# A change to a kernel

A Trainium2 kernel in raw Bass. Each change is traced through the code before it is run; then its result is given, and at the end why.

## The inputs

From the reference program:

~~~python
kernel_name = 'mk_seq_postln_d1_jaxref_r4_5f08f1'
~~~

The reference program's inputs, by name, type and shape:

~~~text
L0_attn_x: float32 [2, 2048, 256]
L0_attn_w_in: float32 [256, 1288]
L0_attn_conv_w: float32 [768, 4]
L0_attn_conv_b: float32 [768]
L0_attn_dt_bias: float32 [8]
L0_attn_a_log: float32 [8]
L0_attn_d_skip: float32 [8]
L0_attn_norm_w: float32 [512]
L0_attn_w_out: float32 [512, 256]
L0_attn_w_fc: float32 [256, 1024]
L0_attn_w_proj: float32 [1024, 256]
L0_ffn_w1_w: float32 [1024, 256]
L0_ffn_w1_s: float32 [1024]
L0_ffn_w2_w: float32 [1024, 256]
L0_ffn_w2_s: float32 [1024]
L0_ffn_h1_w: float32 [1024, 1024]
L0_ffn_h1_s: float32 [1024]
L0_ffn_h2_w: float32 [1024, 1024]
L0_ffn_h2_s: float32 [1024]
L0_ffn_w3_w: float32 [256, 1024]
L0_ffn_w3_s: float32 [256]
~~~

## The kernel

This version passes the check below. Parts that the changes do not touch are left out, as marked.

~~~python
from contextlib import ExitStack
import concourse.bass as bass
from concourse import mybir
F32 = mybir.dt.float32
F32R = mybir.dt.float32r
I32 = mybir.dt.int32
ALU = mybir.AluOpType
ACT = mybir.ActivationFunctionType
AX = mybir.AxisListType
P = 128
TILE = 512
CH = TILE // P
D = 256
KD = D // P
# ... lines 15 to 18 left out
CONV = INNER + 2 * P
MC = CONV // P
# ... lines 21 to 23 left out
HID = 4 * D
# ... lines 25 to 31 left out
C_ACT = ["cums"] + [f"{n}{c}" for c in range(CH) for n in ("xt", "dlo", "dhi")]
M_ACT = [f"fc{j}" for j in range(KH)]
FM_ACT = F_ACT[:7] + [n for c in range(CH) for n in (f"fc{c}", f"z{c}")] + M_ACT[CH:]
# ... lines 35 to 41 left out
CF_DVE = C_DVE[:_at] + F_DVE + C_DVE[_at:]
M_DVE = [f"yT{CH - 1}", f"wo{CH - 1}", "hT0", "hT1"]
FIRST = (F_ACT, F_DVE, F_DVE)
HI = lambda order: [n for n in order if "T" in n]
LOOP = (C_ACT + FM_ACT, CF_DVE + M_DVE, HI(CF_DVE + M_DVE))
LAST = (C_ACT + M_ACT, C_DVE + M_DVE, HI(C_DVE + M_DVE))
ACT_BANKS, DVE_BANKS = 2, 3
assert len(LOOP[0]) % ACT_BANKS == 0 and len(LOOP[1]) % DVE_BANKS == 0
B_ACT_BANKS, B_DVE_BANKS = 4, 2
NBA, NBD = 3 * KH, KD + KH
FFN_COLS = {"w1": (0, KD, HID), "w2": (KD * HID, KD, HID), "h1": (2 * KD * HID, KH, HID),
            "h2": ((2 * KD + KH) * HID, KH, HID), "w3": ((2 * KD + 2 * KH) * HID, KH, D)}
FFN_WORDS = (2 * KD + 2 * KH) * HID + KH * D
CHECKS = 4
class Where:
    def __init__(self, orders, i):
        self.orders = orders
        self.base = [0 if orders is FIRST else len(f) + len(o) * i for f, o in zip(FIRST, LOOP)]
        self.first = [0 if orders is FIRST else len(f) for f in FIRST]
    def act(self, name):
        return self.base[0] + self.orders[0].index(name)
    def dve(self, name):
        return self.base[1] + self.orders[1].index(name)
    def hi(self, name):
        return self.base[2] + self.orders[2].index(name)
    def act_bank(self, name):
        return (self.first[0] + self.orders[0].index(name)) % ACT_BANKS
    def dve_bank(self, name):
        return ACT_BANKS + (self.first[1] + self.orders[1].index(name)) % DVE_BANKS
# ... lines 71 to 73 left out
def post_ln_block(nc, x, w_in, conv_w, conv_b, dt_bias, a_log, d_skip, norm_w, w_out, w_fc, w_proj,
                  w_ffn, s1, s2, sh1, sh2, s3, out, seq_len):
    N = x.shape[0]
    TILES = N // TILE
    SEQ_TILES = seq_len // TILE
    PIECE = FFN_WORDS // TILES
    LOW = PIECE // CHECKS
    assert PIECE * TILES == FFN_WORDS and LOW * CHECKS == PIECE and KH * D <= PIECE
    ctx = ExitStack()
    with ctx:
        def sb(name, shape, dt=F32, into=ctx):
            return into.enter_context(nc.sbuf_tensor(name, shape, dt))
        def sem(name):
            return ctx.enter_context(nc.semaphore(name))
        class Steps:
            def __init__(self, eng, s, base):
                self.eng, self.s, self.base, self.n = eng, s, base, 0
            def mark(self, ins):
                self.n += 1
                ins.then_inc(self.s, 1)
                return self.n
            def wait(self, n):
                self.eng.wait_ge(self.s, self.base + n)
            def link(self, ins):
                self.wait(self.mark(ins))
        def layer_norm_stats(step, src, bn, mv, eps):
# ... lines 100 to 103 left out
            step.mark(tt(mv[:, 0, :], bn[:, :, 1], bn[:, :, 4], ALU.add))
            step.mark(tt(mv[:, 2, :], bn[:, :, 1], bn[:, :, 4], ALU.subtract))
            step.link(tt(mv[:, 1, :], bn[:, :, 2], bn[:, :, 5], ALU.add))
            step.mark(ts(mv[:, 0, :], mv[:, 0, :], 0.5, None, ALU.mult))
            step.mark(tt(mv[:, 2, :], mv[:, 2, :], mv[:, 2, :], ALU.mult))
            step.link(ts(mv[:, 1, :], mv[:, 1, :], 1.0 / D, eps, ALU.mult, ALU.add))
            return nc.vector.scalar_tensor_tensor(out=mv[:, 1, :], in0=mv[:, 2, :], scalar=0.25,
                                                  in1=mv[:, 1, :], op0=ALU.mult, op1=ALU.add)
        STAT_STEPS = CH + 6
        rows = lambda ap, at: (ap.rearrange("n f -> (n f)")[bass.ds(at, TILE * D)]
                               .rearrange("(c p f) -> p c f", p=P, f=D))
        banks = [ctx.enter_context(nc.psum_tensor(f"bank{i}", [P, 512], F32)) for i in range(8)]
        raw = nc.dram_tensor("ffn_raw", (P, FFN_WORDS), F32, kind="Internal").ap()
        x1_dram = nc.dram_tensor("x1_rows", (N, D), F32, kind="Internal").ap()
        ident, ones = sb("ident", [P, P]), sb("ones", [P, P])
        eps = sb("eps", [P, 4])
        lowsum = sb("lowsum", [P, TILES * CHECKS])
# ... lines 121 to 128 left out
        A = lambda name, shape, dt=F32: sb(name, shape, dt, a_ctx)
        tri_le = A("tri_le", [P, P])
        tri_gt = A("tri_gt", [P, P])
        keep = A("keep", [P, TILES], I32)
        w_in_hi, w_in_lo = A("w_in_hi", [P, KD, PROJ], F32R), A("w_in_lo", [P, KD, PROJ], F32R)
        w_out_hi, w_out_lo = A("w_out_hi", [P, KI, D], F32R), A("w_out_lo", [P, KI, D], F32R)
        w_fc_hi, w_fc_lo = A("w_fc_hi", [P, KD, HID], F32R), A("w_fc_lo", [P, KD, HID], F32R)
        w_pj_hi, w_pj_lo = A("w_pj_hi", [P, KH, D], F32R), A("w_pj_lo", [P, KH, D], F32R)
        conv_w_sb, conv_b_sb = A("conv_w_sb", [P, MC, TAPS]), A("conv_b_sb", [P, MC])
        dt_bias_b, neg_a, dskip_b = A("dt_bias_b", [P, HEADS]), A("neg_a", [P, HEADS]), A("dskip_b", [P, HEADS])
        norm_w_sb, a_log_b = A("norm_w_sb", [P, KI]), A("a_log_b", [P, HEADS])
        x_in, x_res = A("x_in", [P, CH, D]), A("x_res", [P, CH, D])
        junk = A("junk", [P, INNER])
        xn = A("xn", [P, CH, D])
        xnT_hi, xnT_lo = A("xnT_hi", [P, KD, TILE], F32R), A("xnT_lo", [P, KD, TILE], F32R)
        xp = A("xp", [P, MC, HALO + TILE])
        xc = A("xc", [P, MC, TILE])
        z_s = A("z_s", [P, CH, INNER])
        dtT = A("dtT", [P, TILE])
# ... lines 148 to 152 left out
        bn, mv, rsv = A("bn", [P, CH, 6]), A("mv", [P, 3, CH]), A("rsv", [P, CH])
# ... lines 154 to 157 left out
        S = A("S", [P, 2, INNER])
        tmp = A("tmp", [P, INNER])
        yT_hi, yT_lo = A("yT_hi", [P, KI, P], F32R), A("yT_lo", [P, KI, P], F32R)
        h = A("h", [P, CH, D])
        hT_hi, hT_lo = A("hT_hi", [P, KD, TILE], F32R), A("hT_lo", [P, KD, TILE], F32R)
        MB = 3
        m_fc = A("m_fc", [P, 2, TILE])
        m_hi, m_lo = A("m_hi", [P, MB, TILE], F32R), A("m_lo", [P, MB, TILE], F32R)
        x1 = A("x1", [P, CH, D])
        chk = A("chk", [P, PIECE])
        st_bank = banks[5]
        pj_banks = banks[6:8]
        staged = [(xp[:].rearrange("p m n -> p (m n)")[:, 0:KD * PROJ], w_in_hi, w_in_lo, w_in),
                  (x1[:].rearrange("p c n -> p (c n)"), w_out_hi, w_out_lo, w_out),
                  (E[:].rearrange("p b h n -> p (b h n)"), w_fc_hi, w_fc_lo, w_fc),
                  (chk[:, 0:KH * D], w_pj_hi, w_pj_lo, w_proj)]
        flat3 = lambda ap: ap[:].rearrange("p k n -> p (k n)")
        s_x = sem("x_loaded")
        s_xres = sem("x_kept")
# ... lines 177 to 180 left out
        s_di = sem("dve_item_ready")
        s_dd = sem("dve_item_drained")
        s_hi = sem("activation_hi_ready")
        s_dtl = sem("dt_log_ready")
        s_dtv = sem("dt_biased")
        s_a = sem("a_ready")
        s_cv = sem("conv_ready")
        s_xc = sem("xc_ready")
        s_halo = sem("halo_kept")
        s_start = sem("halo_and_state_cleared")
        s_ra = sem("masked_a_ready")
        s_M = sem("decayed_scores_ready")
        s_u = sem("u_ready")
        s_sdec = sem("state_decayed")
        s_si = sem("state_item_ready")
        s_sup = sem("state_updated")
        s_y = sem("y_ready")
        s_rsy = sem("y_rstd_ready")
        s_r2h = sem("h_rstd_ready")
        s_m = sem("m_ready")
        s_mh = sem("m_hi_ready")
        s_ml = sem("m_lo_ready")
        s_mld = sem("m_lo_ready_by_dve")
        s_dtt = sem("dt_turned")
        s_pj = sem("proj_ready")
# ... lines 206 to 211 stand in the diff
        s_raw = sem("ffn_piece_stored")
        s_low = sem("low_bits_ready")
        s_sum = sem("low_bits_summed")
        s_as = sem("act_step")
        s_ds = sem("dve_step")
        def m_split(eng, i, j):
            if j < CH:
                eng.wait_ge(s_ml, CH * i + j + 1)
            else:
                eng.wait_ge(s_mld, (KH - CH) * i + j - CH + 1)
        MASKS = 12
        with nc.Block() as block:
            @block.sync
            def _(sp):
                def load_x(t, at):
                    ge(sp, s_xres, t)
                    sp.dma_start(x_in[:], rows(x, at)).then_inc(s_x, 16)
                def load_piece(i, at):
                    ge(sp, s_sum, CHECKS * i)
                    sp.dma_start(chk[:], w_ffn[:, bass.ds(at, PIECE)]).then_inc(s_chk, 16)
                def store_piece(i, at):
                    sp.wait_ge(s_chk, 16 * i + 16)
                    sp.dma_start(raw[:, bass.ds(at, PIECE)], chk[:]).then_inc(s_raw, 16)
                def store_x1(i, at):
                    sp.wait_ge(s_x1, CH * i + CH)
                    sp.dma_start(rows(x1_dram, at), x1[:]).then_inc(s_x1o, 16)
                sp.sem_inc(s_x1o, 1)
                load_x(0, 0)
                for (dst, hi, lo, src), s in zip(staged, s_stage):
                    sp.dma_start(dst.rearrange("p (k n) -> p k n", n=src.shape[1]),
                                 src.rearrange("(k p) n -> p k n", p=P)).then_inc(s, 16)
                    if s is s_stage[0]:
                        for dst, src in ((a_log_b, a_log.partition_broadcast(P)),
                                         (dt_bias_b, dt_bias.partition_broadcast(P)),
                                         (dskip_b, d_skip.partition_broadcast(P)),
                                         (norm_w_sb, norm_w), (conv_w_sb, conv_w), (conv_b_sb, conv_b)):
                            sp.dma_start(dst[:], src).then_inc(s_params, 16)
# ... lines 249 to 261 stand in the diff
            @block.tensor
            def _(pe):
                def three(o, hi, lo, rhi, rlo, first, last):
                    pe.matmul(o, lo, rhi, start=first, stop=False, skip_group_check=True)
                    pe.matmul(o, hi, rlo, start=False, stop=False, skip_group_check=True)
                    return pe.matmul(o, hi, rhi, start=False, stop=last, skip_group_check=True)
                def act_item(w, name):
                    pe.wait_ge(s_ad, w.act(name) + 1)
                    return banks[w.act_bank(name)]
                def dve_item(w, name):
                    pe.wait_ge(s_dd, w.dve(name) + 1)
                    return banks[w.dve_bank(name)]
                def dve_drained(w, name):
                    pe.wait_ge(s_dd, w.dve(name) + 1 + DVE_BANKS)
                def turn_xn(w, t):
                    pe.wait_ge(s_xn, CH * t + CH)
                    for k in range(KD):
                        b = dve_item(w, f"xnT{k}")
                        for c in range(CH):
                            last = pe.transpose(b[:, c * P:(c + 1) * P], xn[:, c, k * P:(k + 1) * P], ident[:])
                        last.then_inc(s_di, 1)
                def xbc(w, m):
                    b = act_item(w, f"xbc{m}")
                    cols = slice(INNER + m * P, INNER + (m + 1) * P)
                    for k in range(KD):
                        last = three(b[:], w_in_hi[:, k, cols], w_in_lo[:, k, cols],
# ... lines 288 to 316 left out
                def pre(w, i, c):
                    tok = slice(c * P, (c + 1) * P)
                    b = act_item(w, f"xt{c}")
                    pe.wait_ge(s_xc, MC * i + MC)
# ... lines 321 to 352 left out
                def out_rows(w, i, c):
                    b = dve_item(w, f"wo{c}")
                    dve_drained(w, f"yT{c}")
                    for k in range(KI):
                        last = three(b[:, 0:D], yT_hi[:, k, :], yT_lo[:, k, :],
# ... lines 358 to 375 left out
                def proj(w, i, j):
                    m_split(pe, i, j)
                    if j == 0:
                        pe.wait_ge(s_pjd, CH * i + 1)
                    for c in range(CH):
                        tok = slice(c * P, (c + 1) * P)
                        o = pj_banks[c // 2][:, (c % 2) * D:(c % 2 + 1) * D]
# ... lines 383 to 385 left out
                def iteration(w, i, more):
                    sums_of_a(w, i)
                    pre(w, i, 0)
                    for c in range(CH):
                        if c < CH - 1:
                            pre(w, i, c + 1)
                        if c > 0:
                            turn_y(w, i, c - 1)
                        main(w, i, c)
                        if c > 0:
                            out_rows(w, i, c - 1)
                        if more and c == TURN_XN:
                            turn_xn(w, i + 1)
                    if more:
                        dt_rows(w)
                        xbc(w, 4)
                    turn_y(w, i, CH - 1)
                    if more:
                        turn_dt(w, i + 1)
                        xbc(w, 5)
                    out_rows(w, i, CH - 1)
                    if more:
                        xbc(w, 0)
                    if more:
                        xbc(w, 1)
                    turn_h(w, i)
                    if more:
                        xbc(w, 2)
                        xbc(w, 3)
                    for j in range(KH):
                        fc(w, i, j)
                        if j > 1:
                            proj(w, i, j - 2)
                        if more and j < CH:
                            z_rows(w, j)
                    proj(w, i, KH - 2)
                    proj(w, i, KH - 1)
                w = Where(FIRST, 0)
# ... lines 424 to 434 left out
                with pe.Fori(0, TILES - 1) as i:
                    iteration(Where(LOOP, i), i, True)
                iteration(Where(LAST, TILES - 1), TILES - 1, False)
            @block.scalar
            def _(act):
# ... lines 440 to 449 left out
                def x_rms(step, t):
                    act.wait_ge(s_x, 16 * t + 16)
                    for c in range(CH):
                        step.link(nc.scalar.activation(junk[:, 0:D], x_in[:, c, :], ACT.Square,
                                                       accum_out=ssx[:, c:c + 1]))
                    step.link(nc.scalar.activation(lnx, ssx, ACT.Ln, scale=1.0 / D, bias=eps[:, 0:1]))
# ... lines 456 to 467 left out
                def softplus(step, t):
# ... lines 469 to 471 left out
                    nc.scalar.activation(ln_dt, e_dt, ACT.Ln, bias=eps[:, 2:3]).then_inc(s_dtl, 1)
# ... lines 473 to 477 left out
                def conv_silu(t, n):
                    m = CONV_ORDER[n]
                    act.wait_ge(s_cv, MC * t + n + 1)
# ... lines 481 to 493 left out
                def gate_rms(step, w, i, c):
# ... lines 495 to 497 left out
                    step.link(nc.scalar.activation(lny[:, c:c + 1], ssy[:, c:c + 1], ACT.Ln,
                                                   scale=1.0 / INNER, bias=eps[:, 1:2]))
# ... lines 500 to 510 left out
                def h_rms(step, w):
                    act.wait_ge(s_dd, w.dve(f"wo{CH - 1}") + 1 + DVE_BANKS)
                    for c in range(CH):
                        step.link(nc.scalar.activation(junk[:, 0:D], h[:, c, :], ACT.Square,
                                                       accum_out=ssh[:, c:c + 1]))
                    step.link(nc.scalar.activation(lnh, ssh, ACT.Ln, scale=1.0 / D, bias=eps[:, 0:1]))
                    nc.scalar.activation(r2h, lnh, ACT.Exp, scale=-1.0).then_inc(s_r2h, 1)
# ... lines 518 to 529 left out
                def iteration(w, i, more):
                    per = C_STEPS + X_STEPS + DT_STEPS
                    step = Steps(act, s_as, X_STEPS + DT_STEPS + per * i)
                    act.preload_act_table_set(LOG_EXP)
                    b = item(w, "cums")
                    nc.scalar.activation(dec[:].rearrange("p n c -> p (n c)"), b[:, 0:3 * CH * HEADS],
                                         ACT.Exp).then_inc(s_ad, 1)
                    pre(w, i, 0)
                    for c in range(CH):
                        if c < CH - 1:
                            pre(w, i, c + 1)
                        if c > 0:
                            yT(w, c - 1)
                            gate_rms(step, w, i, c - 1)
                        if c > 0:
                            low_sum(i, c - 1)
                        if more and c == 1:
                            x_rms(step, i + 1)
                        if more and c == TURN_XN:
                            xnT(w)
                    if more:
                        dt_copy(w)
                        xbc(w, i + 1, 4)
                    yT(w, CH - 1)
                    gate_rms(step, w, i, CH - 1)
                    low_sum(i, CH - 1)
                    if more:
                        xbc(w, i + 1, 5)
                        xbc(w, i + 1, 0)
                        xbc(w, i + 1, 1)
                        softplus(step, i + 1)
                    hT(w)
# ... lines 562 to 569 stand in the diff
                        if more and j < 2:
                            conv_silu(i + 1, j)
                        if more and 2 <= j < MC:
                            conv_silu(i + 1, j)
                    assert step.n == (per if more else C_STEPS), step.n
                step = Steps(act, s_as, 0)
                act.preload_act_table_set(LOG_EXP)
                act.wait_ge(s_masks, MASKS)
                x_rms(step, 0)
                act.wait_ge(s_stage[0], 16)
                nc.scalar.activation(flat3(w_in_hi), staged[0][0], ACT.Copy).then_inc(s_whi, 1)
                w = Where(FIRST, 0)
                xnT(w)
                act.wait_ge(s_params, 96)
                nc.scalar.activation(neg_a[:], a_log_b[:], ACT.Exp).then_inc(s_nega, 1)
                act.wait_ge(s_wlo, 1)
                dt_copy(w)
                for j, m in enumerate(CONV_ORDER):
                    xbc(w, 0, m)
                    if j == 3:
                        softplus(step, 0)
                    if j % 2:
                        n = j // 2 + 1
                        act.wait_ge(s_stage[n], 16)
                        if n == 1:
                            act.wait_ge(s_nw, KI)
# ... lines 596 to 598 left out
                for n in range(MC):
                    conv_silu(0, n)
                act.wait_ge(s_wlo, len(staged))
                assert step.n == X_STEPS + DT_STEPS
                with act.Fori(0, TILES - 1) as i:
                    iteration(Where(LOOP, i), i, True)
                iteration(Where(LAST, TILES - 1), TILES - 1, False)
            @block.gpsimd
            def _(pool):
                pool.memset(ident[:], 0.0).then_inc(s_masks, 1)
                pool.memset(ones[:], 1.0).then_inc(s_masks, 1)
                for n, v in enumerate((EPS_OUT, EPS_GATE, 1.0, -0.5)):
                    pool.memset(eps[:, n:n + 1], v).then_inc(s_masks, 1)
                pool.memset(S[:, 0, :], 0.0).then_inc(s_masks, 1)
                pool.memset(dtT[:], 0.0).then_inc(s_masks, 1)
                pool.wait_ge(s_masks, 2)
                pool.affine_select(out=ident[:], in_=ident[:], compare_op=ALU.not_equal, fill=1.0, base=0,
                                   pattern=[[-1, P]], channel_multiplier=1).then_inc(s_masks, 1)
                pool.affine_select(out=tri_le[:], in_=ones[:], compare_op=ALU.is_ge, fill=0.0, base=0,
                                   pattern=[[1, P]], channel_multiplier=-1).then_inc(s_masks, 1)
                pool.affine_select(out=tri_gt[:], in_=ones[:], compare_op=ALU.is_gt, fill=0.0, base=0,
                                   pattern=[[-1, P]], channel_multiplier=1).then_inc(s_masks, 1)
                pool.memset(rsv[:], 0.0).then_inc(s_masks, 1)
                for n in range(1, len(staged)):
                    st, hi, lo, _ = staged[n]
                    pool.wait_ge(s_wlo, n)
                    pool.wait_ge(s_whi, n + 1)
                    nc.gpsimd.tensor_tensor(flat3(lo), st, flat3(hi).bitcast(F32), ALU.subtract).then_inc(s_wlo, 1)
                bc = lambda ap: ap.unsqueeze(2).broadcast_to([P, HEADS, HDIM])
                heads = lambda ap: ap.rearrange("p (h d) -> p h d", h=HEADS)
                def masked_a(w, i, c):
                    if c >= 2:
                        pool.wait_ge(s_ai, w.act(f"dhi{c - 2}") + 1)
                    nc.gpsimd.tensor_tensor(
# ... lines 633 to 639 stand in the diff
                        pool.wait_ge(s_ad, w.act(f"xt{c}") + 1 + ACT_BANKS)
                        if c >= 2:
                            pool.wait_ge(s_si, CH * i + c - 1)
                        nc.gpsimd.tensor_tensor(heads(u[:, b, :]), heads(xt[:, b, :]), bc(dt[:, hs]),
                                                ALU.mult).then_inc(s_u, 1)
                        pool.wait_ge(s_u, 3 * (CH * i + c) + 1)
                        nc.gpsimd.tensor_tensor(heads(ud[:, b, :]), heads(u[:, b, :]), bc(dec[:, 1, hs]),
                                                ALU.mult).then_inc(s_u, 1)
                        if c >= 2:
                            pool.wait_ge(s_rsy, CH * i + c - 1)
                            pool.wait_ge(s_di, w.dve(f"yT{c - 2}") + 1)
                        nc.gpsimd.tensor_tensor(heads(y[:, b, :]), heads(xt[:, b, :]), bc(dskip_b[:]),
                                                ALU.mult).then_inc(s_u, 1)
                        pool.wait_ge(s_sup, CH * i + c + 1)
                        nc.gpsimd.tensor_tensor(heads(S[:, o, :]), heads(S[:, b, :]), bc(dec[:, 2, hs]),
# ... lines 655 to 660 stand in the diff
                                                ALU.subtract).then_inc(s_ml, 1)
                    if more:
# ... lines 663 to 675 stand in the diff
            def _(dve):
                dve.sem_inc(s_dd, DVE_BANKS)
                dve.sem_inc(s_sup, 1)
                dve.sem_inc(s_pjd, 1)
                heads = lambda ap: ap.rearrange("p (h d) -> p h d", h=HEADS)
# ... lines 681 to 687 stand in the diff
                def lo_part(w, name, hi, lo):
                    dve.wait_ge(s_hi, w.hi(name) + 1)
                    nc.vector.tensor_tensor(lo, banks[w.dve_bank(name)][:], hi.bitcast(F32),
                                            ALU.subtract).then_inc(s_dd, 1)
                def norm_x(t):
                    dve.wait_ge(s_rsx, t + 1)
                    for c in range(CH):
                        nc.vector.tensor_scalar(xn[:, c, :], x_in[:, c, :], rsx[:, c:c + 1], None,
                                                ALU.mult).then_inc(s_xn, 1)
                def xnT(w):
                    for k in range(KD):
                        lo_part(w, f"xnT{k}", xnT_hi[:, k, :], xnT_lo[:, k, :])
                def taps(step, w, t, ms):
                    marks = {}
                    for tap in range(TAPS):
                        for m in ms:
                            src = xp[:, m, tap:tap + TILE]
                            cw = conv_w_sb[:, m, tap:tap + 1]
                            if tap == 0:
                                dve.wait_ge(s_ad, w.act(f"xbc{m}") + 1 + ACT_BANKS)
                                marks[m] = step.mark(nc.vector.tensor_scalar(xc[:, m, :], src, cw, None, ALU.mult))
                                continue
                            step.wait(marks[m])
                            ins = nc.vector.scalar_tensor_tensor(out=xc[:, m, :], in0=src, scalar=cw,
                                                                 in1=xc[:, m, :], op0=ALU.mult, op1=ALU.add)
                            if tap == TAPS - 1:
# ... lines 714 to 728 left out
                def halo(t):
                    dve.wait_ge(s_cv, MC * t + MC)
                    k = keep[:, bass.ds(t, 1)].unsqueeze(2).broadcast_to([P, MC, HALO])
                    nc.vector.tensor_tensor(xp[:, :, 0:HALO].bitcast(I32), xp[:, :, TILE:].bitcast(I32), k,
                                            ALU.bitwise_and).then_inc(s_halo, 1)
                def pre(step, w, i, c):
# ... lines 735 to 742 left out
                    nc.vector.tensor_tensor(e, e, Gm[:, c % 2, :].unsqueeze(1).broadcast_to([P, HEADS, P]),
                                            ALU.mult).then_inc(s_M, 1)
                def main(step, w, i, c):
# ... lines 746 to 748 left out
                    nc.vector.tensor_tensor(heads(tmp[:]), heads(b[:]),
                                            dec[:, 0, hs].unsqueeze(2).broadcast_to([P, HEADS, HDIM]),
# ... lines 751 to 760 left out
                    else:
                        step.link(ins)
                        nc.vector.tensor_tensor(o.bitcast(I32), o.bitcast(I32),
                                                keep[:, bass.ds(i, 1)].broadcast_to([P, INNER]),
                                                ALU.bitwise_and).then_inc(s_sup, 1)
                    dve.wait_ge(s_dd, w.dve(f"ydiag{c}") + 1 + DVE_BANKS)
                    nc.vector.tensor_tensor(yc, tmp[:], z_s[:, c, :], ALU.mult).then_inc(s_y, 1)
                def yT(w, c):
                    lo_part(w, f"yT{c}", flat3(yT_hi), flat3(yT_lo))
                def add_out(w, i, c):
                    b = item(w, f"wo{c}")
                    dve.wait_ge(s_rsy, CH * i + c + 1)
                    dve.wait_ge(s_xres, i + 1)
                    nc.vector.scalar_tensor_tensor(out=h[:, c, :], in0=b[:, 0:D], scalar=rsy[:, c:c + 1],
                                                   in1=x_res[:, c, :], op0=ALU.mult, op1=ALU.add).then_inc(s_dd, 1)
                def low_bits(i, n):
                    if n == 0:
                        dve.wait_ge(s_raw, 16 * i + 16)
                    part = chk[:, n * LOW:(n + 1) * LOW].bitcast(I32)
                    nc.vector.tensor_scalar(part, part, LOW_BITS, None,
                                            ALU.bitwise_and).then_inc(s_low, 1)
                def hT(w):
                    for k in range(KD):
                        lo_part(w, f"hT{k}", hT_hi[:, k, :], hT_lo[:, k, :])
                def m_lo_part(i, j):
                    dve.wait_ge(s_mh, KH * i + j + 1)
                    nc.vector.tensor_tensor(m_lo[:, j % MB, :], m_fc[:, j % 2, :], m_hi[:, j % MB, :].bitcast(F32),
                                            ALU.subtract).then_inc(s_mld, 1)
                def x_plus_h(step, w):
# ... lines 790 to 796 stand in the diff
                    step.wait(xh)
                    for c in range(CH):
# ... lines 799 to 806 stand in the diff
                        nc.vector.tensor_scalar(x1[:, c, :], x1[:, c, :], mv[:, 0, c:c + 1], rsv[:, c:c + 1],
# ... lines 808 to 814 stand in the diff
                    for c in range(CH):
                        if c < CH - 1:
                            pre(step, w, i, c + 1)
                        if c > 0:
                            yT(w, c - 1)
                        if more and c == TURN_XN:
                            norm_x(i + 1)
                        main(step, w, i, c)
                        if c > 0:
                            add_out(w, i, c - 1)
# ... lines 825 to 830 stand in the diff
                        taps(step, w, i + 1, (4,))
                    add_out(w, i, CH - 1)
                    hT(w)
                    xh = x_plus_h(step, w)
                    if more:
                        taps(step, w, i + 1, (5,))
                        taps(step, w, i + 1, (0, 1))
                        dt_and_a(step, i + 1)
                        taps(step, w, i + 1, (2, 3))
# ... lines 840 to 849 stand in the diff
                for k in range(KI):
                    part = staged[1][0][:, k * D:(k + 1) * D]
                    nc.vector.tensor_scalar(part, part, norm_w_sb[:, k:k + 1], None, ALU.mult).then_inc(s_nw, 1)
                nc.vector.memset(keep[:], -1).then_inc(s_start, 1)
                for n, t in enumerate(range(SEQ_TILES - 1, TILES, SEQ_TILES)):
                    dve.wait_ge(s_start, n + 1)
                    nc.vector.memset(keep[:, t:t + 1], 0).then_inc(s_start, 1)
                step = Steps(dve, s_ds, 0)
                norm_x(0)
                dve.wait_ge(s_x, 16)
                keep_x(0)
                w = Where(FIRST, 0)
                dve.wait_ge(s_whi, 1)
                nc.vector.tensor_tensor(flat3(w_in_lo), staged[0][0], flat3(w_in_hi).bitcast(F32),
                                        ALU.subtract).then_inc(s_wlo, 1)
                xnT(w)
                dve.wait_ge(s_wlo, 1)
                nc.vector.memset(xp[:, :, 0:HALO], 0.0).then_inc(s_start, 1)
                dve.wait_ge(s_nega, 1)
                nc.vector.tensor_scalar(neg_a[:], neg_a[:], -1.0, None, ALU.mult).then_inc(s_nega, 1)
                dve.wait_ge(s_start, 2 + TILES // SEQ_TILES)
                bias_dt(0)
                taps(step, w, 0, (4, 5))
                taps(step, w, 0, (0, 1))
                dve.wait_ge(s_nega, 2)
                dt_and_a(step, 0)
# ... lines 876 to 882 stand in the diff
        w1_sb, w2_sb = sb("w1_sb", [P, KD, HID], F32R), sb("w2_sb", [P, KD, HID], F32R)
        h1_sb, h2_sb = sb("h1_sb", [P, KH, HID], F32R), sb("h2_sb", [P, KH, HID], F32R)
        w3_sb = sb("w3_sb", [P, KH, D], F32R)
        scale = sb("scale", [P, 4, KH])
        s3_b = sb("s3_b", [P, D])
        x1_in, x1_res = sb("x1_in", [P, CH, D]), sb("x1_res", [P, CH, D])
        x1T_hi, x1T_lo = sb("x1T_hi", [P, KD, TILE], F32R), sb("x1T_lo", [P, KD, TILE], F32R)
        hA_hi, hA_lo = sb("hA_hi", [P, KH, TILE], F32R), sb("hA_lo", [P, KH, TILE], F32R)
        hB_hi, hB_lo = sb("hB_hi", [P, KH, TILE], F32R), sb("hB_lo", [P, KH, TILE], F32R)
        FULL = 3
        TURN, BEHIND = KH - 2, 3
        full = sb("full", [P, FULL, TILE])
        gate = sb("gate", [P, 2, TILE])
        o_sb = sb("o_sb", [P, CH, D])
        low_all = sb("low_all", [P, 1])
        inexact = sb("inexact", [1, 2])
        bn_b, mv_b = sb("bn_b", [P, CH, 6]), sb("mv_b", [P, 3, CH])
        rsv_b = sb("rsv_b", [P, CH])
        t_bank = lambda i: banks[B_ACT_BANKS + i % B_DVE_BANKS]
        g_bank = lambda i: banks[i % B_ACT_BANKS]
        acc = banks[6:8]
        s_par = sem("ffn_params_loaded")
        s_h1 = sem("h1_loaded")
        s_h2 = sem("h2_loaded")
        s_w3 = sem("w3_loaded")
        s_w = [sem(f"{n}_loaded") for n in ("w1", "w2")]
# ... lines 909 to 928 left out
        with nc.Block() as block:
            @block.sync
            def _(sp):
                def load(at):
                    sp.dma_start(x1_in[:], rows(x1_dram, at)).then_inc(s_x1i, 16)
                def store(i, at):
                    sp.wait_ge(s_o, CH * i + CH)
                    sp.dma_start(rows(out, at), o_sb[:]).then_inc(s_store, 16)
                def weights(name, dst, s):
                    at, k, n = FFN_COLS[name]
                    sp.dma_start(flat3(dst).bitcast(F32), raw[:, at:at + k * n]).then_inc(s, 16)
                sp.sem_inc(s_store, 1)
# ... lines 941 to 943 left out
                for n, s in enumerate((s1, s2, sh1, sh2)):
                    sp.dma_start(scale[:, n, :], s).then_inc(s_par, 16)
                sp.dma_start(s3_b[:], s3.partition_broadcast(P)).then_inc(s_par, 16)
# ... lines 947 to 949 left out
                sp.wait_ge(s_kept, 1)
                sp.wait_ge(s_td, KD + B_DVE_BANKS)
                load(TILE * D)
                with sp.Fori(0, TILES - 2) as i:
                    at, at_next = sp.snap(i * (TILE * D)), sp.snap((i + 2) * (TILE * D))
                    store(i, at)
                    sp.wait_ge(s_kept, i + 2)
                    load(at_next)
                store(TILES - 2, (TILES - 2) * TILE * D)
                store(TILES - 1, (TILES - 1) * TILE * D)
                sp.wait_ge(s_store, 16 * TILES + 1)
            @block.tensor
            def _(pe):
# ... lines 963 to 975 left out
                def tile(i, exact, more, first):
                    def two(o, w, hi, lo, first, last, rows_out=False):
                        for n, v in enumerate((lo, hi)):
                            ww, vv = (w, v) if exact else (w.bitcast(F32), v.bitcast(F32))
                            a_, b_ = (vv, ww) if rows_out else (ww, vv)
                            ins = pe.matmul(o, a_, b_, start=first and n == 0, stop=last and n == 1,
# ... lines 982 to 998 left out
                    def out_rows(j):
# ... lines 1000 to 1002 left out
                        for c in range(CH):
                            tok = slice(c * P, (c + 1) * P)
                            last = two(acc[c // 2][:, (c % 2) * D:(c % 2 + 1) * D], w3_sb[:, j, :], hA_hi[:, j, tok],
                                       hA_lo[:, j, tok], j == 0 and c % 2 == 0, j == KH - 1, rows_out=True)
                        last.then_inc(s_acc, 1)
                    if first:
# ... lines 1009 to 1011 left out
                    if first:
                        pe.wait_ge(s_h2, 16)
                        pe.wait_ge(s_w3, 16)
                    for j in range(KH):
                        if more and j == TURN:
# ... lines 1017 to 1029 left out
                def tiles(exact):
                    tile(0, exact, True, True)
                    with pe.Fori(1, TILES - 1) as i:
                        tile(i, exact, True, False)
                    tile(TILES - 1, exact, False, False)
# ... lines 1035 to 1039 left out
            def _(act):
# ... lines 1041 to 1046 left out
                def tile(i, more):
# ... lines 1048 to 1059 left out
                    for n in range(KH, 3 * KH):
# ... lines 1061 to 1064 left out
                        if more and n == 2 * KH + TURN - 1:
                            turned(i + 1)
                turned(0)
                with act.Fori(0, TILES - 1) as i:
                    tile(i, True)
                tile(TILES - 1, False)
            @block.gpsimd
            def _(pool):
                with pool.Fori(0, TILES) as i:
                    pool.wait_ge(s_mvb, i + 1)
                    nc.gpsimd.tensor_tensor(rsv_b[:], mv_b[:, 1, :], eps[:, 3:4].broadcast_to([P, CH]),
                                            ALU.pow).then_inc(s_rsb, 1)
            @block.vector
            def _(dve):
# ... lines 1079 to 1084 left out
                B_STEPS = 2 + STAT_STEPS
# ... lines 1086 to 1092 left out
                def tile(i, more, first):
# ... lines 1094 to 1111 left out
                    if not first:
                        finish(i - 1, True)
                    for n in range(KH, 3 * KH):
# ... lines 1115 to 1119 left out
                        if more and n == 2 * KH + TURN - 1:
                            turned(i + 1)
                def finish(i, more):
                    step = Steps(dve, s_bstep, B_STEPS * i)
                    dve.wait_ge(s_acc, KH * i + KH)
                    dve.wait_ge(s_store, 16 * i + 1)
                    for n in range(2):
                        nc.vector.tensor_tensor(o_sb[:, 2 * n:2 * n + 2, :], acc[n][:].rearrange("p (c n) -> p c n", c=2),
                                                s3_b[:].unsqueeze(1).broadcast_to([P, 2, D]), ALU.mult).then_inc(s_accd, 1)
# ... lines 1129 to 1134 left out
                    assert step.n == B_STEPS
                    if more:
# ... lines 1137 to 1145 left out
                with dve.Fori(1, TILES - 1) as i:
                    tile(i, True, False)
                tile(TILES - 1, False, False)
                finish(TILES - 1, False)
# ... lines 1150 to 1186 left out
~~~

## The check

Each version is built for the chip and then run in the instruction-level simulator with its race detector on. The run must end, and the outputs must be finite and agree with the reference within bounds. A version can fail by a data race, a semaphore race, a deadlock, NaN or inf, wrong values, a read of memory that it has not written, or a refusal by the build. The simulator fills memory that was never written with NaN and refuses most reads of bytes that still belong to an earlier tile.

## Change 1, to the kernel above

~~~diff
--- before.py
+++ after.py
@@ -206,6 +206,7 @@
         s_pjd = sem("proj_drained")
         s_mv = sem("ln_var_ready")
         s_rsv = sem("ln_rstd_ready")
+        s_ls = sem("ln_step")
         s_x1 = sem("x1_ready")
         s_x1o = sem("x1_stored")
         s_chk = sem("ffn_piece_loaded")
@@ -249,13 +250,17 @@
                 sp.wait_ge(s_wlo, len(staged))
                 load_piece(0, 0)
                 store_piece(0, 0)
-                with sp.Fori(0, TILES - 1) as i:
-                    at, at_next = sp.snap(i * (TILE * D)), sp.snap((i + 1) * (TILE * D))
+                load_x(1, TILE * D)
+                load_piece(1, PIECE)
+                store_piece(1, PIECE)
+                with sp.Fori(1, TILES - 1) as i:
+                    at, at_next = sp.snap((i - 1) * (TILE * D)), sp.snap((i + 1) * (TILE * D))
                     p_next = sp.snap((i + 1) * PIECE)
                     load_x(i + 1, at_next)
+                    store_x1(i - 1, at)
                     load_piece(i + 1, p_next)
                     store_piece(i + 1, p_next)
-                    store_x1(i, at)
+                store_x1(TILES - 2, (TILES - 2) * TILE * D)
                 store_x1(TILES - 1, (TILES - 1) * TILE * D)
                 sp.wait_ge(s_x1o, 16 * TILES + 1)
                 sp.wait_ge(s_raw, 16 * TILES)
@@ -562,8 +567,9 @@
                     if more:
                         xbc(w, i + 1, 2)
                         xbc(w, i + 1, 3)
-                    h_rms(step, w)
                     for j in range(KH):
+                        if j == MC:
+                            h_rms(step, w)
                         fc(w, i, j)
                         if more and j < CH:
                             z_silu(w, i + 1, j)
@@ -633,7 +639,11 @@
                         RA[:, c % 2, :, :],
                         a[:, c * HEADS:(c + 1) * HEADS].unsqueeze(2).broadcast_to([P, HEADS, P]),
                         tri_le[:].unsqueeze(1).broadcast_to([P, HEADS, P]), ALU.mult).then_inc(s_ra, 1)
-                def iteration(w, i, more):
+                def x1_rstd(i):
+                    pool.wait_ge(s_mv, i + 1)
+                    nc.gpsimd.tensor_tensor(rsv[:], mv[:, 1, :], eps[:, 3:4].broadcast_to([P, CH]),
+                                            ALU.pow).then_inc(s_rsv, 1)
+                def iteration(w, i, more, first=False):
                     for c in range(CH):
                         b, o = c % 2, 1 - c % 2
                         hs = slice(c * HEADS, (c + 1) * HEADS)
@@ -655,6 +665,8 @@
                                                 ALU.mult).then_inc(s_sdec, 1)
                         if c < CH - 2:
                             masked_a(w, i, c + 2)
+                        if c == 1 and not first:
+                            x1_rstd(i - 1)
                     for j in range(CH):
                         pool.wait_ge(s_mh, KH * i + j + 1)
                         nc.gpsimd.tensor_tensor(m_lo[:, j % MB, :], m_fc[:, j % 2, :], m_hi[:, j % MB, :].bitcast(F32),
@@ -663,13 +675,13 @@
                         pool.wait_ge(s_a, i + 2)
                         masked_a(w, i + 1, 0)
                         masked_a(w, i + 1, 1)
-                    pool.wait_ge(s_mv, i + 1)
-                    nc.gpsimd.tensor_tensor(rsv[:], mv[:, 1, :], eps[:, 3:4].broadcast_to([P, CH]),
-                                            ALU.pow).then_inc(s_rsv, 1)
+                    else:
+                        x1_rstd(i)
                 pool.wait_ge(s_a, 1)
                 for c in range(2):
                     masked_a(Where(FIRST, 0), 0, c)
-                with pool.Fori(0, TILES - 1) as i:
+                iteration(Where(LOOP, 0), 0, True, first=True)
+                with pool.Fori(1, TILES - 1) as i:
                     iteration(Where(LOOP, i), i, True)
                 iteration(Where(LAST, TILES - 1), TILES - 1, False)
             @block.vector
@@ -681,7 +693,7 @@
                 per_chunk = lambda ap: ap.unsqueeze(1).broadcast_to([P, CH, HEADS])
                 chunks = lambda ap: ap.rearrange("p (c h) -> p c h", c=CH)
                 F_STEPS = MC * (TAPS - 1) + 4
-                CM_STEPS = 2 * CH + 2 + STAT_STEPS
+                CM_STEPS = 2 * CH + 2
                 def item(w, name):
                     dve.wait_ge(s_di, w.dve(name) + 1)
                     return banks[w.dve_bank(name)]
@@ -790,7 +802,7 @@
                     dve.wait_ge(s_dd, w.dve("hT1") + 1 + DVE_BANKS)
                     step.mark(nc.vector.tensor_tensor(x_res[:], x_res[:], h[:], ALU.add))
                     return step.n
-                def norm_x1(step, i, xh):
+                def sum_x1(step, i, xh):
                     dve.wait_ge(s_pj, KH * i + KH)
                     dve.wait_ge(s_r2h, i + 1)
                     dve.wait_ge(s_x1o, 16 * i + 1)
@@ -799,8 +811,10 @@
                         nc.vector.scalar_tensor_tensor(
                             out=x1[:, c, :], in0=pj_banks[c // 2][:, (c % 2) * D:(c % 2 + 1) * D],
                             scalar=r2h[:, c:c + 1], in1=x_res[:, c, :], op0=ALU.mult, op1=ALU.add).then_inc(s_pjd, 1)
-                    dve.wait_ge(s_pjd, CH * i + CH + 1)
+                def norm_x1(i):
+                    step = Steps(dve, s_ls, STAT_STEPS * i)
                     layer_norm_stats(step, x1, bn, mv, EPS_LN).then_inc(s_mv, 1)
+                    assert step.n == STAT_STEPS
                 def scale_x1(i):
                     dve.wait_ge(s_rsv, i + 1)
                     for c in range(CH):
@@ -808,7 +822,7 @@
                                                 ALU.subtract, ALU.mult).then_inc(s_x1, 1)
                 def keep_x(t):
                     nc.vector.tensor_copy(x_res[:], x_in[:]).then_inc(s_xres, 1)
-                def iteration(w, i, more):
+                def iteration(w, i, more, first=False):
                     per = F_STEPS + CM_STEPS
                     step = Steps(dve, s_ds, F_STEPS + per * i)
                     pre(step, w, i, 0)
@@ -825,6 +839,10 @@
                         if more and c == TURN_XN:
                             xnT(w)
                         low_bits(i, c)
+                        if c == 0 and not first:
+                            norm_x1(i - 1)
+                        if c == 1 and not first:
+                            scale_x1(i - 1)
                     yT(w, CH - 1)
                     if more:
                         bias_dt(i + 1)
@@ -840,10 +858,13 @@
                         halo(i + 1)
                     for j in range(CH, KH):
                         m_lo_part(i, j)
-                    norm_x1(step, i, xh)
+                    sum_x1(step, i, xh)
+                    dve.wait_ge(s_pjd, CH * i + CH + 1)
                     if more:
                         keep_x(i + 1)
-                    scale_x1(i)
+                    else:
+                        norm_x1(i)
+                        scale_x1(i)
                     assert step.n == (per if more else CM_STEPS), step.n
                 dve.wait_ge(s_stage[1], 16)
                 dve.wait_ge(s_params, 96)
@@ -876,7 +897,8 @@
                 taps(step, w, 0, (2, 3))
                 halo(0)
                 assert step.n == F_STEPS
-                with dve.Fori(0, TILES - 1) as i:
+                iteration(Where(LOOP, 0), 0, True, first=True)
+                with dve.Fori(1, TILES - 1) as i:
                     iteration(Where(LOOP, i), i, True)
                 iteration(Where(LAST, TILES - 1), TILES - 1, False)
         a_ctx.close()
~~~

### Trace

1. Hunks in order.
- New semaphore `s_ls`.
- SP: `load_x(1)`, `load_piece(1)`, `store_piece(1)` are peeled off. The loop starts at 1, stores tile i-1 and does so before `load_piece(i+1)`. A `store_x1(TILES - 2)` follows the loop. Touches x_in, chk, raw, x1, x1_dram, s_xres, s_sum, s_x1, s_x1o.
- ACT: `h_rms` moves from before the KH loop to `j == MC`. Touches h, junk, ssh, lnh, r2h, s_r2h.
- Pool: `x1_rstd` becomes a helper, called for i-1 after c == 1, and for the last tile at the end. Iteration 0 is peeled. Touches mv, rsv, s_mv, s_rsv.
- DVE: `CM_STEPS` loses `STAT_STEPS`; `norm_x1` splits into `sum_x1` (end of iteration i) and `norm_x1(i - 1)` (c == 0 of the next), with `scale_x1(i - 1)` at c == 1. The s_pjd wait moves in front of `keep_x`. Iteration 0 is peeled. Touches x1, bn, mv, rsv, x_res, s_ls, s_ds.

2. Step counts. The printed statistics mark six times (tt, tt, tt, ts, tt, ts), and `STAT_STEPS = CH + 6` leaves CH marks for the left-out per-chunk lines, so `assert step.n == STAT_STEPS` agrees with the old accounting. The s_ls base is `STAT_STEPS * i`: with CH = 4, tile 0 covers 1 to 10, tile 1 11 to 20. `norm_x1` runs once per tile in order: tile 0 in iteration 1, tile TILES-2 in the last iteration at c == 0, tile TILES-1 at its end. `sum_x1` only waits with `step`, so removing exactly `STAT_STEPS` from `CM_STEPS` keeps the s_ds bases right. Closed.

3. Does `norm_x1(i)` read x1 before the sums land? `sum_x1` adds four to s_pjd, and `dve.wait_ge(s_pjd, CH * i + CH + 1)` follows it in the same iteration. For i = 0 the value is 5: one initial plus four. The DVE has therefore waited for all four writes before it starts iteration 1. The same wait stands before `keep_x(i + 1)` overwrites x_res, which the sums read. The VectorE page of the Trainium skill warns that a same-engine read-after-write needs a semaphore; this wait supplies it, and the s_ls links supply it inside the statistics.

4. x1 reuse. `sum_x1(1)` overwrites x1 and waits `s_x1o >= 16 * 1 + 1`, i.e. the store of tile 0. SP at i = 1 runs `load_x(2)` (needs s_xres 2, from `keep_x(1)` at the end of iteration 0), then `store_x1(0)`, which needs s_x1 4, from `scale_x1(0)` at DVE iteration 1, c == 1. That is before `sum_x1(1)` in DVE order, so the wait can be met. In the last iteration `sum_x1(TILES-1)` needs the store of TILES-2, which is issued right after the loop. `store_x1(TILES-1)` then needs s_x1 `4*TILES`, after the final `scale_x1`. Stores on s_x1o never overlap, because each scale follows a sum that waited for the previous store.

5. Can SP block itself? At i = 1 `store_x1(0)` now stands before `load_piece(2)`. The first compute that needs piece 2 is `low_bits(2, 0)` in iteration 2. Iteration 1 needs s_raw 32, which comes from the peeled `store_piece(1)`; its `load_piece(1)` needs s_sum 4, from ACT `low_sum(0, 3)` in iteration 0. `x_rms(2)` in ACT iteration 1 needs `load_x(2)`, which comes before the store. Last trip i = TILES-2: x TILES-1 loaded, x1 TILES-3 stored, piece TILES-1 loaded and stored. No index is skipped or repeated: x 0, 1, then 2 to TILES-1; pieces likewise; x1 0 to TILES-3 in the loop and two after it. chk reuse is still ordered by s_raw, s_low, s_sum.

6. Is there a cycle between DVE and Pool? DVE iteration i: main(0), low_bits(0), `norm_x1(i-1)` raising s_mv to i, then c == 1 work, then `scale_x1(i-1)` waiting for s_rsv i. Pool raises s_rsv after its c == 1 body. That body waits for the xt1 drain, its own s_u, `s_sup >= 4i + 2` (main(0), counting the initial increment), and in `masked_a(w, i, 3)` for dhi1 from the PE. PE issues `pre(w, i, 1)` before main(0). Nothing printed here waits for scale_x1; Pool also issues u, ud and y of chunk 1 before x1_rstd, so DVE main(1) is not starved by it. Parts of the PE and DVE bodies are left out, but nothing printed closes a cycle.

7. mv and rsv. Pool reads mv after `s_mv >= i + 1`. The next statistics overwrite mv one iteration later, after `scale_x1(i)` waited for s_rsv. Pool overwrites rsv only after the next s_mv, which follows the earlier `scale_x1` on DVE. The VectorE page describes held starts and warns about RAW; here the write-after-read has long intervening work, and s_x1 is waited by SP before the store that `sum_x1(i+1)` waits for, so the scale reads are complete as well. In the last iteration scale_x1(TILES-2), its store and sum_x1(TILES-1) precede the final statistics. Closed by the `s_x1o` wait.

8. `h_rms` move. KH = 8 and MC = 6 (xbc 0 to 5), so `j == MC` is met once, also in LAST. Its s_dd wait for wo3 was due long before. The functions now in front of it, `fc`, `z_silu` and `conv_silu`, take no `step`, so the s_as numbers of `h_rms` do not change. Is r2h needed earlier? The printed reader is `sum_x1` after `s_r2h >= i + 1`, which also waits for s_pj of all eight columns. fc 6 and 7 follow h_rms on ACT, and the wo3 drain needs neither, so there is no loop. h is next overwritten by `add_out(i+1, 0)`, behind that s_r2h wait. r2h is rewritten after the next wo3 drain, after the sums were waited on through s_pjd.

9. Tables. `h_rms` uses Ln and Exp after the silus, where the active set may differ. The ScalarE page says that the compiler back end puts a load before every activation that needs one. The bodies of the silus are left out, so nothing shows a missing load; cost is the likely effect.

10. Peeled iteration 0 uses `Where(LOOP, 0)`: base is len(FIRST part), the same value the loop register gave. PE and ACT still loop from 0 with the same totals. `bass.ds(0, 1)` on keep is the form `halo(0)` already takes. Printed waits at i = 0 are at least 1. Pool skips x1_rstd, and DVE skips norm and scale, both for tile 0 only, under the same `first` flag, so s_mv and s_rsv stay paired.

11. Operands: x1_rstd's pow on Pool has the same SBUF operands as before, with no PSUM. Memory growth is nil, and one semaphore is added; the left-out list prevents an exact count, but the printed ones are far below 256.

12. Weighing. The riskiest access is the deferred in-place normalisation of x1 against the next sums; `dve.wait_ge(s_x1o, 16 * i + 1)` with the shifted `store_x1(i - 1, at)` closes it. The remaining doubt is in left-out bodies (table loads, waits in the peeled iteration). The forecast is a pass.

Verdict before the run: it passes the check (chance of passing: 85 in 100).

### Result

The version passed the check.

## Why change 1 passed

A near version failed with a data race:

~~~text
RaceCondition: Single-core race (core 0)
WRITE(x_res) without proper synchronization with prior op READ(x_res) which is DVE instruction #138, but this WRITE is only synchronized with DVE instructions through #137.
Prior Instruction I-2421 : DVE TensorScalarPtr wait:S[dve_step]>=35 out=[dt.float32@x1_set:[[1024, 128], [1, 256]]] in=[dt.float32@bank6_set:[[512, 128], [1, 256]], dt.float32@stat_set+32:[[36, 128], [1, 1]], dt.float32@x_res_set:[[1024, 128], [1, 256]]] op0=AluOpType.mult reverse0=False op1=AluOpType.add reverse1=False apply_transpose=False is_tensor_scalar_addr=False is_scalar_tensor_tensor=True is_tensor_tensor_scan=False negate_second_output=False  update:S[proj_drained]++1
[cut]
~~~

From that version to this one:

~~~diff
--- before.py
+++ after.py
@@ -813,5 +813,4 @@
                             scalar=r2h[:, c:c + 1], in1=x_res[:, c, :], op0=ALU.mult, op1=ALU.add).then_inc(s_pjd, 1)
                 def norm_x1(i):
-                    dve.wait_ge(s_pjd, CH * i + CH + 1)
                     step = Steps(dve, s_ls, STAT_STEPS * i)
                     layer_norm_stats(step, x1, bn, mv, EPS_LN).then_inc(s_mv, 1)
@@ -861,4 +860,5 @@
                         m_lo_part(i, j)
                     sum_x1(step, i, xh)
+                    dve.wait_ge(s_pjd, CH * i + CH + 1)
                     if more:
                         keep_x(i + 1)
~~~

The easiest place to break was the end of the DVE iteration. `sum_x1` reads `x_res` in four `scalar_tensor_tensor` instructions, each raising `s_pjd` by one, and `keep_x(i + 1)` then overwrites all of `x_res`. In the original kernel the wait `dve.wait_ge(s_pjd, CH * i + CH + 1)` stood inside `norm_x1`, ahead of `keep_x`, so it ordered two things: the reads of `x_res` before the overwrite, and the writes of `x1` before the statistics.

Deferring the statistics to the next iteration separates these two uses. In the near version the wait went with `norm_x1(i)`, so nothing stood between the sums and `keep_x`. The printed part of the message does not name the writer, but it fits this, as `keep_x` is the next write of `x_res` in the code: the WRITE of `x_res` is synchronized with DVE "only" through #137, while the prior READ is #138, a `TensorScalarPtr` that writes `x1`, reads bank6 and `x_res`, and updates `proj_drained`. That is one of the `sum_x1` instructions.

The passing version puts the wait after `sum_x1(step, i, xh)` and before `keep_x(i + 1)`. For i = 0 it asks for 5: the initial one plus four. It still covers the later statistics, since the DVE passes it before the next iteration. The rule that the message supports is that on DVE an overwrite needs a wait or an explicit drain that covers the earlier read, even when the same engine made that read.

On a chip. No chip run of this version is shown, and a pass in the simulator leaves that open.

The trace in hindsight. The forecast was right. Step 3 decided it: it named the moved `s_pjd` wait, its value 5 for i = 0, and that it stands before `keep_x(i + 1)`, which is what the near version lacked. Step 12 ranked `x1` against the next sums as riskiest, while the near version failed on `x_res`; that is a ranking, and the covering line was already quoted.

Step 7 argues wrongly in "here the write-after-read has long intervening work": work orders nothing. The order for `rsv` is `scale_x1` raising `s_x1`, SP's store, then the `s_x1o` wait in the next `sum_x1`, before the next `s_mv`; the step gives that chain too.

Step 6 is too wide in "Nothing printed here waits for scale_x1": SP's `store_x1` waits for `s_x1`, which `scale_x1` raises, as step 4 says. Step 10 is false in "both for tile 0 only": the work is skipped in iteration 0, where no earlier tile exists, and tile 0 gets it in iteration 1, as step 2 says.

Steps 2, 6, 8 and 9 lean partly on left-out lines. The run settles the doubts in step 12 for the simulator only.

To carry over. When a block is deferred to the next loop iteration, list every access that its leading wait protected, including a same-engine overwrite that stays behind, and check that the wait still precedes each of them.
